# Inter-chunk attention term rebuilt as cross-chunk scores in place of a carried state, across PE, ACT, DVE and Pool

A Trainium2 kernel in raw Bass, reviewed for correctness before it was run.

## The reference

~~~python
import numpy as np
import jax
import jax.numpy as jnp
def _softmax(x, axis=-1):
    return jax.nn.softmax(x, axis=axis)
def _gelu(x):
    return jax.nn.gelu(x, approximate=True)
def _silu(x):
    return jax.nn.silu(x)
def _sigmoid(x):
    return jax.nn.sigmoid(x)
def _layernorm(x, axis=-1, eps=1e-05):
    m = jnp.mean(x, axis=axis, keepdims=True)
    v = jnp.var(x, axis=axis, keepdims=True)
    return (x - m) / jnp.sqrt(v + eps)
def _scatter_add(tgt, idx, src, axis=0):
    return tgt.at[idx].add(src)
def _segment_sum(src, seg, n):
    return jax.ops.segment_sum(src, seg, n)
kernel_name = 'mk_adaln_d1_jaxref_r8_8339ff'
def setup_inputs(seed: int=0):
    np.random.seed(seed)
    _w = jnp.asarray
    def _L0_attn_setup():
        import jax, jax.numpy as jnp
        import numpy as np
        from jax import lax
        H, KVH, D, CHUNK = (32, 8, 128, 128)
        ROPE_THETA = 10000.0
        RMS_EPS = 1e-05
        def _rope_tables(L):
            inv_freq = 1.0 / ROPE_THETA ** (jnp.arange(0, D, 2, dtype=jnp.float32) / D)
            ang = jnp.arange(L, dtype=jnp.float32)[:, None] * inv_freq
            cos = jnp.concatenate([jnp.cos(ang), jnp.cos(ang)], axis=-1)[:, None, :]
            sin = jnp.concatenate([jnp.sin(ang), jnp.sin(ang)], axis=-1)[:, None, :]
            return (cos, sin)
        def _apply_rope(x, cos, sin):
            half = D // 2
            rot = jnp.concatenate([-x[..., half:], x[..., :half]], axis=-1)
            return x * cos + rot * sin
        key = jax.random.key(seed)
        ks = jax.random.split(key, 10)
        B, L, HID = (1, 512, 512)
        s = lambda fan: 1.0 / np.sqrt(fan)
        return {'hidden_states': jax.random.normal(ks[0], (B, L, HID), jnp.float32), 'Wq': jax.random.normal(ks[1], (H * D, HID), jnp.float32) * s(HID), 'Wk': jax.random.normal(ks[2], (KVH * D, HID), jnp.float32) * s(HID), 'Wv': jax.random.normal(ks[3], (KVH * D, HID), jnp.float32) * s(HID), 'Wo': jax.random.normal(ks[4], (HID, H * D), jnp.float32) * s(H * D), 'Wg': jax.random.normal(ks[5], (H * D, HID), jnp.float32) * (s(HID) * 2 ** (-2.5)), 'Win': jax.random.normal(ks[6], (H, HID), jnp.float32) * s(HID), 'dt_bias': jnp.zeros((H,), jnp.float32), 'A_log_bias': jnp.log(jax.random.uniform(ks[7], (H,), jnp.float32, 1.0, 16.0)), 'gnorm_w': jnp.ones((D,), jnp.float32)}
    _L0_attn_in = _L0_attn_setup()
    def _L0_ffn_setup():
        import jax, jax.numpy as jnp
        import numpy as np
        HIDDEN = 512
        INTER = 1376
        key = jax.random.key(seed)
        k0, k1, k2, k3 = jax.random.split(key, 4)
        scale_h = 1.0 / np.sqrt(HIDDEN)
        scale_i = 1.0 / np.sqrt(INTER)
        return {'x': jax.random.normal(k0, (4, 32, HIDDEN), dtype=jnp.float32), 'w_gate': jax.random.normal(k1, (INTER, HIDDEN), dtype=jnp.float32) * scale_h, 'w_up': jax.random.normal(k2, (INTER, HIDDEN), dtype=jnp.float32) * scale_h, 'w_down': jax.random.normal(k3, (HIDDEN, INTER), dtype=jnp.float32) * scale_i}
    _L0_ffn_in = _L0_ffn_setup()
    _L0_c = _w((lambda *s: np.random.randn(*s).astype(np.float32) * 0.05)(4, 512))
    _L0_wmod = _w((lambda *s: np.random.randn(*s).astype(np.float32) * 0.05)(512, 6 * 512) * 512 ** (-0.5))
    _d = {'L0_attn_hidden_states': _L0_attn_in['hidden_states'], 'L0_attn_Wq': _L0_attn_in['Wq'], 'L0_attn_Wk': _L0_attn_in['Wk'], 'L0_attn_Wv': _L0_attn_in['Wv'], 'L0_attn_Wo': _L0_attn_in['Wo'], 'L0_attn_Wg': _L0_attn_in['Wg'], 'L0_attn_Win': _L0_attn_in['Win'], 'L0_attn_dt_bias': _L0_attn_in['dt_bias'], 'L0_attn_A_log_bias': _L0_attn_in['A_log_bias'], 'L0_attn_gnorm_w': _L0_attn_in['gnorm_w'], 'L0_ffn_w_gate': _L0_ffn_in['w_gate'], 'L0_ffn_w_up': _L0_ffn_in['w_up'], 'L0_ffn_w_down': _L0_ffn_in['w_down'], 'L0_c': _L0_c, 'L0_wmod': _L0_wmod}
    _x0 = _d['L0_attn_hidden_states']
    _d['L0_attn_hidden_states'] = jax.random.normal(jax.random.fold_in(jax.random.key(seed), 1), (4, 256, 512), dtype=_x0.dtype)
    del _x0
    return _d
def reference(L0_attn_hidden_states, L0_attn_Wq, L0_attn_Wk, L0_attn_Wv, L0_attn_Wo, L0_attn_Wg, L0_attn_Win, L0_attn_dt_bias, L0_attn_A_log_bias, L0_attn_gnorm_w, L0_ffn_w_gate, L0_ffn_w_up, L0_ffn_w_down, L0_c, L0_wmod):
    def _L0_attn_ref(hidden_states, Wq, Wk, Wv, Wo, Wg, Win, dt_bias, A_log_bias, gnorm_w):
        import jax, jax.numpy as jnp
        import numpy as np
        from jax import lax
        H, KVH, D, CHUNK = (32, 8, 128, 128)
        ROPE_THETA = 10000.0
        RMS_EPS = 1e-05
        def _rope_tables(L):
            inv_freq = 1.0 / ROPE_THETA ** (jnp.arange(0, D, 2, dtype=jnp.float32) / D)
            ang = jnp.arange(L, dtype=jnp.float32)[:, None] * inv_freq
            cos = jnp.concatenate([jnp.cos(ang), jnp.cos(ang)], axis=-1)[:, None, :]
            sin = jnp.concatenate([jnp.sin(ang), jnp.sin(ang)], axis=-1)[:, None, :]
            return (cos, sin)
        def _apply_rope(x, cos, sin):
            half = D // 2
            rot = jnp.concatenate([-x[..., half:], x[..., :half]], axis=-1)
            return x * cos + rot * sin
        B, L, HID = hidden_states.shape
        NC = L // CHUNK
        q = (hidden_states @ Wq.T).reshape(B, L, H, D)
        k = (hidden_states @ Wk.T).reshape(B, L, KVH, D)
        v = (hidden_states @ Wv.T).reshape(B, L, KVH, D)
        cos, sin = _rope_tables(L)
        q = _apply_rope(q, cos, sin)
        k = _apply_rope(k, cos, sin)
        k = jnp.repeat(k, H // KVH, axis=2)
        v = jnp.repeat(v, H // KVH, axis=2)
        dt = jax.nn.softplus(hidden_states @ Win.T + dt_bias)
        A = -jnp.exp(A_log_bias)
        g = dt * A
        def chunked(t):
            return t.transpose(0, 2, 1, 3).reshape(B, H, NC, CHUNK, D)
        qc, kc = (chunked(q), chunked(k))
        xc = chunked(v * dt[..., None])
        gc = g.transpose(0, 2, 1).reshape(B, H, NC, CHUNK)
        G = jnp.cumsum(gc, axis=-1)
        scores = jnp.einsum('bhnid,bhnjd->bhnij', qc, kc)
        idx = jnp.arange(CHUNK)
        causal = idx[:, None] >= idx[None, :]
        decay = jnp.where(causal, jnp.exp(G[..., :, None] - G[..., None, :]), 0.0)
        y_intra = jnp.einsum('bhnij,bhnjd->bhnid', scores * decay, xc)
        Glast = G[..., -1:]
        k_dec = kc * jnp.exp(Glast - G)[..., None]
        cstates = jnp.einsum('bhnjd,bhnje->bhnde', k_dec, xc)
        chunk_decay = jnp.exp(G[..., -1])
        def step(state, inp):
            dec, cs = inp
            return (state * dec + cs, state)
        init = jnp.zeros((B, H, D, D), hidden_states.dtype)
        _, prev = lax.scan(step, init, (chunk_decay.transpose(2, 0, 1)[..., None, None], cstates.transpose(2, 0, 1, 3, 4)))
        prev = prev.transpose(1, 2, 0, 3, 4)
        y_inter = jnp.einsum('bhnid,bhnde->bhnie', qc * jnp.exp(G)[..., None], prev)
        y = (y_intra + y_inter).reshape(B, H, L, D).transpose(0, 2, 1, 3)
        rms = jnp.sqrt(jnp.mean(jnp.square(y), axis=-1, keepdims=True) + RMS_EPS)
        y = y / rms * gnorm_w
        gate = (hidden_states @ Wg.T).reshape(B, L, H, D)
        y = y * (gate * jax.nn.sigmoid(gate))
        return y.reshape(B, L, H * D) @ Wo.T
    def _L0_ffn_ref(x, w_gate, w_up, w_down):
        import jax, jax.numpy as jnp
        import numpy as np
        HIDDEN = 512
        INTER = 1376
        gate = jax.nn.silu(jnp.einsum('bsh,ih->bsi', x, w_gate))
        up = jnp.einsum('bsh,ih->bsi', x, w_up)
        return jnp.einsum('bsi,hi->bsh', gate * up, w_down)
    x = L0_attn_hidden_states
    mod = (_silu(L0_c) @ L0_wmod).reshape(L0_c.shape[0], 6, 1, -1)
    sa, ca, ga, sb, cb, gb = (mod[:, 0], mod[:, 1], mod[:, 2], mod[:, 3], mod[:, 4], mod[:, 5])
    ga = (2 * (ga >= 0) - 1) * jnp.maximum(jnp.abs(ga), 0.25)
    gb = (2 * (gb >= 0) - 1) * jnp.maximum(jnp.abs(gb), 0.25)
    h = _layernorm(x, axis=-1) * (1 + ca) + sa
    x = x + ga * _L0_attn_ref(h, L0_attn_Wq, L0_attn_Wk, L0_attn_Wv, L0_attn_Wo, L0_attn_Wg, L0_attn_Win, L0_attn_dt_bias, L0_attn_A_log_bias, L0_attn_gnorm_w)
    h = _layernorm(x, axis=-1) * (1 + cb) + sb
    x = x + gb * _L0_ffn_ref(h, L0_ffn_w_gate, L0_ffn_w_up, L0_ffn_w_down)
    return x
_drawn_inputs = setup_inputs
def setup_inputs(seed=0):
    import zlib
    import numpy as np
    out = dict(_drawn_inputs(seed))
    spreads = {'L0_attn_dt_bias': (0.0, 0.1), 'L0_attn_gnorm_w': (1.0, 0.2)}
    factors = {}
    for name, (base, spread) in spreads.items():
        noise = np.random.default_rng([zlib.crc32(name.encode()), seed]).standard_normal(out[name].shape)
        drawn = base * np.exp(spread * noise) if base else spread * noise
        out[name] = jnp.asarray(drawn.astype(out[name].dtype))
    for name, factor in factors.items():
        out[name] = (out[name] * factor).astype(out[name].dtype)
    return out
~~~

## The kernel before

This version passed the check below.

Parts that the change does not touch are left out, as marked.

~~~python
from contextlib import ExitStack
import concourse.bass as bass
from concourse import mybir
ALU = mybir.AluOpType
ACT = mybir.ActivationFunctionType
F32 = mybir.dt.float32
F32R = mybir.dt.float32r
P = 128
B, L, HID = 4, 256, 512
H, KVH, D = 32, 8, 128
CHUNK = 128
INTER = 1376
EPS = 1e-5
GRP = H // KVH
KT = HID // P
NT = B * L // P
CPB = L // CHUNK
IT = -(-INTER // P)
HALF = B * L // 2
assert CHUNK == P and D == P and CPB == 2 and HALF == 512 and GRP == 4 and NT == 8
C_ID, C_COST, C_SINT, C_COS, C_SIN, C_TRI, C_END = 0, 128, 384, 640, 896, 1152, 1280
EXP_CAP = 1e18
MASKED = -1e30
POOL_TILES = 7
SERIES, INNER = (13, 11, 9, 7, 5, 3), 3
CHAIN_ABS = 3
CHAIN_SQUARE = CHAIN_ABS + 4
CHAIN_G = CHAIN_SQUARE + 1 + len(SERIES) + 4
CHAIN_DIFF = CHAIN_G + 1
CHAIN_END = CHAIN_DIFF + 1
GUARD_END = 4
SA, CA, GA, SB, CB, GB = range(6)
# ... lines 33 to 40 left out
def build(nc, x_in, cT_in, wmod_in, wq_in, wg_in, wkv_in, wo_in, win_in, rows_in, gnorm_in,
          wgu_in, wd_in, cst_in, out):
    modrow = nc.dram_tensor("modrow", (2, B * HID), F32, kind="Internal").ap()
    gT_dram = nc.dram_tensor("gT_dram", (H, B * L), F32, kind="Internal").ap()
    with ExitStack() as outer:
        def sb(name, shape, dt=F32):
            return outer.enter_context(nc.sbuf_tensor(name, shape, dt))
# ... lines 48 to 63 left out
class Norm:
    def __init__(self, ctx, nc, tag, rows, x1, hT_hi, hT_lo, shift, scale, ident, banks,
                 in_place, hf, rows_given=False):
        def sb(name, shape, dt=F32):
            return ctx.enter_context(nc.sbuf_tensor(name + tag, shape, dt))
        def sem(name):
            return ctx.enter_context(nc.semaphore(name + tag))
# ... lines 71 to 119 left out
    def tensor_turn(self, pe, t):
        pe.wait_ge(self.xn_done, t + 1)
        if t >= len(self.ps):
            pe.wait_ge(self.hf_done, t - len(self.ps) + 1)
        for k in range(KT):
            last = self.nc.tensor.transpose(self.bank(t)[:, k], self.xn_of(t)[:, k * P:(k + 1) * P],
                                            self.ident)
        last.then_inc(self.turned, 1)
    def scalar_modulate(self, act, t):
# ... lines 129 to 136 left out
        last.then_inc(self.hf_done, 1)
    def vector_split(self, dve, t, with_lo=True):
        hi, lo = self.hT_hi[:, :, t * P:(t + 1) * P], self.hT_lo[:, :, t * P:(t + 1) * P]
        dve.wait_ge(self.hf_done, t + 1)
        split_hi(self.nc.vector, hi, self.hf[:, t % self.hf_slots]).then_inc(self.hi_done, 1)
        if with_lo:
            dve.wait_ge(self.hi_done, t + 1)
            split_lo(self.nc.vector, lo, self.hf[:, t % self.hf_slots], hi).then_inc(self.lo_done, 1)
    def pool_split_lo(self, pool, t):
        hi, lo = self.hT_hi[:, :, t * P:(t + 1) * P], self.hT_lo[:, :, t * P:(t + 1) * P]
        pool.wait_ge(self.hi_done, t + 1)
        split_lo(self.nc.gpsimd, lo, self.hf[:, t % self.hf_slots], hi).then_inc(self.lo_done, 1)
def block_attention(nc, cst, x1, hT_hi, hT_lo, tok, modT, gnorm, ident, modrow, gT_dram,
                    x_in, cT_in, wmod_in, wq_in, wg_in, wkv_in, wo_in, win_in, rows_in,
                    gnorm_in, cst_in, wgu_in, norm_rows, raw_pair):
    with ExitStack() as ctx:
        def sb(name, shape, dt=F32):
            return ctx.enter_context(nc.sbuf_tensor(name, shape, dt))
        def ps(name):
            return ctx.enter_context(nc.psum_tensor(name, [P, HALF], F32))
        def sem(name):
            return ctx.enter_context(nc.semaphore(name))
# ... lines 159 to 163 left out
        raw_kv, raw_o = raw_pair, sb("raw_o", [P, GRP, HID])
        qT = sb("qT", [P, 2, GRP, HALF])
        sg = sb("sg", [P, 2, GRP, HALF])
        dec = sb("dec", [P, 2, GRP, CPB, CHUNK])
        v_hi, v_lo = sb("v_hi", [P, 2, CPB, D], F32R), sb("v_lo", [P, 2, CPB, D], F32R)
        kT = sb("kT", [P, 2, CPB * CHUNK])
        qe = sb("qe", [P, 2, GRP, CHUNK])
        scal = sb("scal", [P, NT, 3, GRP])
        kr = sb("kr", [P, CPB, D])
        v = sb("v", [P, CPB, D])
        vw = sb("vw", [P, GRP, D])
        state = sb("state", [P, GRP, D])
        work = sb("work", [P, GRP, CHUNK])
        prob, z = work, work
        sq = work[:].rearrange("p h i -> p (h i)")
        prob_hi, prob_lo = (sb(n, [P, GRP, CHUNK], F32R) for n in ("prob_hi", "prob_lo"))
        sq_hi, sq_lo = sb("sq_hi", [P, HALF], F32R), sb("sq_lo", [P, HALF], F32R)
        rms = sb("rms", [P, HALF])
# ... lines 182 to 184 left out
        k_cos, k_sin = (q_cos[:, i * CPB * D:(i + 1) * CPB * D].rearrange("p (c d) -> p c d", c=CPB)
                        for i in range(2))
        prob_tail = sig[:].rearrange("p (h i) -> p h i", h=GRP)
        ones = sb("ones_r", [P, P], F32R)
        eps_col = sb("eps_col", [P, 1])
        future = sb("future", [P, CHUNK])
        ps_q, ps_g, ps_kv, ps_s, ps_y, ps_st, ps_ss, ps_o = (
            ps(n) for n in ("ps_q", "ps_gt", "ps_kv", "ps_s", "ps_y", "ps_st", "ps_ss", "ps_o"))
        silu_c = sb("silu_c", [P, KT * B])
        win, win_hi, win_lo = (w[:].rearrange("p (k h) -> p k h", k=KT) for w in (q_cos, sq_hi, sq_lo))
        rows = vw[:, 1, 0:2 * H].rearrange("p (r h) -> p r h", r=2)
        rate = vw[:, 1, 2 * H:3 * H]
        cT, sig_c = (vw[:, 2, i * KT * B:(i + 1) * KT * B] for i in range(2))
        z1, za, zs, zs2, zq, gdec = (
            raw_o[:, i // 2, i % 2 * NT * H:(i % 2 + 1) * NT * H].rearrange("p (t h) -> p t h", h=H)
            for i in range(6))
        zT = gT = [sq[0:H], rms[0:H]]
        tri = state[:, 0]
        hf = dec[:, 1].rearrange("p (s h) c i -> p s (h c) i", s=2)
        wmod = {SA: qT[:, 1], CA: sg[:, 1]}
        mod_rows = sg[0:B, 0, 0:2]
        ps_rows = {SA: ps_q[0:B], CA: ps_g[0:B]}
        ps_modT = ps_o[:, 0:2 * KT * B].rearrange("p (m k b) -> p m k b", m=2, k=KT)
        ps_z, ps_glast = (ps_o[:, i * NT * H:(i + 1) * NT * H].rearrange("p (t h) -> p t h", h=H)
                          for i in range(2))
        ps_zT = ps_gT = [ps_st, ps_ss]
        wmod[GA] = raw_o
        wmod[GB] = [raw_kv[:, 0:2].rearrange("p k d -> p (k d)"),
                    raw_kv[:, 2:4].rearrange("p k d -> p (k d)"),
                    raw_q[:].rearrange("p k d -> p (k d)"), raw_g[:].rearrange("p k d -> p (k d)")]
        wmod[CB], wmod[SB] = qT[:, 0], sg[:, 0]
        late_rows = dec[0:B, 0].rearrange("p h c i -> p (h c i)")\
            .rearrange("p (m n) -> p m n", m=2)
        gates = [q_sin[0:B], tok[0:B].rearrange("p t r h -> p (t r h)")[:, 0:HID]]
        gmag = q_cos[0:B]
        ps_rows.update({GA: ps_q[0:B], GB: ps_g[0:B], SB: ps_kv[0:B], CB: ps_q[0:B]})
        ps_late_modT = ps_q[:, 0:2 * KT * B].rearrange("p (m k b) -> p m k b", m=2, k=KT)
        grow, x_again = raw_o, [qT[:, 0], sg[:, 0]]
        norm = Norm(ctx, nc, "1", norm_rows, x1, hT_hi, hT_lo, modT[:, 0], modT[:, 1], ident,
                    [ps_s, ps_y, ps_st, ps_ss], True, hf)
        norm2 = Norm(ctx, nc, "2", norm_rows, x1, None, None, None, None, None, None, True, None)
        cosT = cst[:, C_COST:C_COST + L].unsqueeze(1).broadcast_to([P, 2, L])
        sinT = cst[:, C_SINT:C_SINT + L].unsqueeze(1).broadcast_to([P, 2, L])
        cos_k = cst[:, C_COS:C_COS + L].rearrange("p (c d) -> p c d", c=CPB)
        sin_k = cst[:, C_SIN:C_SIN + L].rearrange("p (c d) -> p c d", c=CPB)
        wh_loaded = sem("wh_loaded")
# ... lines 231 to 239 left out
        q_ready = sem("q_ready")
        g_ready = sem("g_ready")
        kv_ready = sem("kv_ready")
        kt_ready = sem("kt_ready")
        s_ready = sem("s_ready")
        y_ready = sem("y_ready")
        st_ready = sem("st_ready")
        ss_ready = sem("ss_ready")
        o_ready = sem("o_ready")
        swap_done = sem("swap_done")
        qsin_done = sem("qsin_done")
        qcos_done = sem("qcos_done")
        rope_done = sem("rope_done")
# ... lines 253 to 259 left out
        v_done = sem("v_done")
        kT_done = sem("kT_done")
        scal_done = sem("scal_done")
        expg_done = sem("expg_done")
        mask_done = sem("mask_done")
        dec_done = sem("dec_done")
        vw_done = sem("vw_done")
        qe_done = sem("qe_done")
        state_done = sem("state_done")
        prob_done = sem("prob_done")
        phi_done = sem("phi_done")
        plo_done = sem("plo_done")
        vlo_done = sem("vlo_done")
        sq_done = sem("sq_done")
        sqhi_done = sem("sqhi_done")
# ... lines 275 to 316 left out
        block = ctx.enter_context(nc.Block())
        def rows_of(t):
            return slice(t % 4 * P, t % 4 * P + P)
        def group_slice(g, b, size):
# ... lines 321 to 340 left out
        def _(sp):
            def load_mod(m):
# ... lines 343 to 345 left out
                else:
                    sp.dma_start(wmod[m][:], wmod_in[m]).then_inc(mod_loaded[m], 16)
            def load_head(g, j, first=False):
                if not first:
                    sp.wait_ge(wh_split, g * 4 + j)
# ... lines 351 to 426 left out
        def _(pe):
# ... lines 428 to 478 left out
            def mod_row(m):
                pe.wait_ge(mod_loaded[m], 16 * KT if m == GB else 16)
                for k in range(KT):
                    last = nc.tensor.matmul(ps_rows[m], silu_c[:, k * B:(k + 1) * B], weights(m, k),
# ... lines 483 to 524 left out
            for t in range(1, 6):
                norm.tensor_turn(pe, t)
            pe.wait_ge(norm.lo_done, CPB)
            kv_batch(0, -1)
            norm.tensor_turn(pe, 6)
# ... lines 530 to 546 left out
            def scores(g, t):
                b, c, half = t // 2, t % 2, t // 4
                pe.wait_ge(kT_done, g * 4 + (b + 1))
                pe.wait_ge(rope_done, g * 8 + (4 * half + 4))
                nc.tensor.matmul(ps_s[:].rearrange("p (h i) -> p h i", h=GRP),
                                 kT[:, b % 2, c * P:(c + 1) * P], qT[:, half, :, rows_of(t)],
                                 start=True, stop=True).then_inc(s_ready, 1)
            def y_product(g, t):
                b, c = t // 2, t % 2
                if c == 1:
                    pe.wait_ge(qe_done, g * 4 + (b + 1))
                    pe.wait_ge(state_done, g * 4 + (b + 1))
                    for h in range(GRP):
                        nc.tensor.matmul(ps_y[:, h * P:(h + 1) * P], state[:, h], qe[:, b % 2, h],
                                         start=h == 0, stop=False)
                pe.wait_ge(vlo_done, g * 4 + (b + 1))
                pe.wait_ge(plo_done, g * 8 + (t + 1))
                p_hi, p_lo = (p[:].rearrange("p h i -> p (h i)") for p in (prob_hi, prob_lo))
                three_products(nc.tensor, ps_y[:], v_hi[:, b % 2, c], v_lo[:, b % 2, c], p_hi, p_lo,
                               c == 0, True).then_inc(y_ready, 1)
            def chunk_state(g, b):
                pe.wait_ge(vw_done, g * 4 + (b + 1))
                nc.tensor.matmul(ps_st[:].rearrange("p (h e) -> p h e", h=GRP), kr[:, 0],
                                 vw[:], start=True, stop=True).then_inc(st_ready, 1)
            def square_sum(g, t):
                pe.wait_ge(sqhi_done, g * 8 + (t + 1))
                nc.tensor.matmul(ps_ss[:], ones[:], sq_hi[:], start=True, stop=False)
                pe.wait_ge(sqlo_done, g * 8 + (t + 1))
                nc.tensor.matmul(ps_ss[:], ones[:], sq_lo[:], start=False, stop=True)\
                    .then_inc(ss_ready, 1)
            def step(g, t, project, next_batch, next_group):
                b, c = t // 2, t % 2
                scores(g, t)
                if project:
                    q_block(g, t)
                out_product(g, t)
                if c == 1 and next_batch:
                    k_turn(g, b)
                y_product(g, t)
                if c == 0:
                    chunk_state(g, b)
                if project:
                    g_block(g, t, 0, KT - 1)
                square_sum(g, t)
                if project:
                    g_block(g, t, KT - 1, KT)
                if c == 0 and next_batch:
                    kv_batch(g, b)
            def tail(g, t):
# ... lines 596 to 598 left out
                    mod_row(GA)
                    out_product(g, t)
                if c == 1:
                    pe.wait_ge(prob_done, g * 8 + (t + 1))
                y_product(g, t)
                if c == 0:
                    chunk_state(g, b)
                    scores(g, t + 1)
                if t == 4:
                    kv_batch(g, b)
                else:
                    pe.wait_ge(lnss_done, g * 8 + t)
                if t == 5:
# ... lines 612 to 628 left out
        def _(act):
            def swap(g, t, first=False):
                act.wait_ge(q_ready, g * 8 + (t + 5))
                if not first:
                    act.wait_ge(rope_done, g * 8 + (t + 4))
                nc.scalar.activation(q_sin[0:64], ps_q[64:128, :], ACT.Copy)
                nc.scalar.activation(q_sin[64:128], ps_q[0:64, :], ACT.Copy).then_inc(swap_done, 1)
            def exp_gate(g, t):
                act.wait_ge(g_ready, g * 8 + (t + 5))
                nc.scalar.activation(sig[:], ps_g[:], ACT.Exp, scale=-1.0).then_inc(esig_done, 1)
            def sigmoid(g, t):
                act.wait_ge(cap_done, g * 8 + (t + 5))
                nc.scalar.activation(sig[:], sig[:], ACT.Ln, bias=1.0).then_inc(lsig_done, 1)
                act.wait_ge(lsig_done, g * 8 + (t + 5))
                nc.scalar.activation(sig[:], sig[:], ACT.Exp, scale=-1.0).then_inc(sig_done, 1)
            def exp_g(g, b):
                par = (b + 1) % 2
                act.wait_ge(dec_loaded, g * 64 + 16 * (b + 2))
                nc.scalar.activation(qe[:, par], dec[:, par, :, 1], ACT.Exp).then_inc(expg_done, 1)
            def decays(g, t):
                bn, c = t // 2 % B, t % 2
                if c == 0:
                    act.wait_ge(mask_done, g * 4 + (t // 2 + 1))
                    act.wait_ge(scal_done, g * 4 + (t // 2 + 1))
                for h in range(GRP):
                    cell = dec[:, bn % 2, h, c]
                    last = nc.scalar.activation(cell, cell, ACT.Exp,
                                                bias=scal[:, bn * CPB + c, 0, h:h + 1])
                last.then_inc(dec_done, 1)
            def copy_v(g, b):
                act.wait_ge(kv_ready, g * 4 + (b + 2))
                if b >= 0:
                    act.wait_ge(vw_done, g * 4 + (b + 1))
                ps_v = ps_kv[:].rearrange("p (c d) -> p c d", c=CPB)[:, :, D:2 * D]
                nc.scalar.activation(v[:], ps_v, ACT.Copy)
                nc.scalar.activation(v_hi[:, (b + 1) % 2], ps_v, ACT.Copy).then_inc(v_done, 1)
            def copy_kT(g, b):
                act.wait_ge(kt_ready, g * 4 + (b + 2))
                nc.scalar.activation(kT[:, (b + 1) % 2], ps_kv[:, 0:CPB * P], ACT.Copy)\
                    .then_inc(kT_done, 1)
            nc.scalar.preload_act_table_set("natural_log_exp_and_others")
            act.dma_start(ident, cst_in[:, C_ID:C_COST]).then_inc(cst_loaded, 16)
            act.dma_start(tri, cst_in[:, C_TRI:C_END]).then_inc(small_loaded, 16)
            act.dma_start(win, win_in).then_inc(small_loaded, 16)
            act.dma_start(rows, rows_in.partition_broadcast(P)).then_inc(small_loaded, 16)
            act.dma_start(gnorm[:], gnorm_in).then_inc(small_loaded, 16)
            act.wait_ge(c_loaded, 16)
            nc.scalar.activation(sig_c, cT, ACT.Exp, scale=-1.0).then_inc(sigc_done, 1)
            norm.scalar_rstd(act, 0)
            for i, m in enumerate((SA, CA)):
                act.wait_ge(rows_ready, i + 1)
                nc.scalar.activation(mod_rows[:, i], ps_rows[m], ACT.Copy).then_inc(rows_copied, 1)
            act.wait_ge(small_loaded, 64)
            nc.scalar.activation(rate, rows[:, 1], ACT.Exp).then_inc(rate_done, 1)
            act.wait_ge(modT_done, 2)
            for t in range(NT):
# ... lines 685 to 687 left out
            for t in range(-4, 0):
# ... lines 689 to 694 left out
                if t == -2:
                    for i in range(2):
                        act.wait_ge(gT_ready, i + 1)
                        nc.scalar.activation(gT[i], ps_gT[i][0:H], ACT.Copy).then_inc(gT_copied, 1)
                        if i == 0:
                            act.wait_ge(cum_ready, 1)
# ... lines 701 to 705 left out
                if t == -4:
                    copy_kT(0, -1)
                    for i in range(2):
                        act.wait_ge(zT_ready, i + 1)
                        nc.scalar.activation(zT[i], ps_zT[i][0:H], ACT.Copy).then_inc(zT_copied, 1)
                    act.wait_ge(chain, CHAIN_ABS)
                    nc.scalar.activation(za, za, ACT.Exp, scale=-1.0).then_inc(exp_done, 1)
                if t == -2:
                    act.wait_ge(chain, CHAIN_DIFF)
                    nc.scalar.activation(zs, zs, ACT.Exp).then_inc(exp_done, 1)
            act.wait_ge(gT_stored, 32)
            act.wait_ge(ones_done, 1)
            def squares(g, t, tail=False):
                if tail:
                    act.wait_ge(zlo_done, g * 8 + (t + 1))
                act.wait_ge(y_ready, g * 8 + (t + 1))
                nc.scalar.activation(sq, ps_y[:], ACT.Square).then_inc(sq_done, 1)
                nc.scalar.activation(sq_hi[:], ps_y[:], ACT.Square).then_inc(sqhi_done, 1)
            def copy_state(g, b):
                act.wait_ge(st_ready, g * 4 + (b + 1))
                nc.scalar.activation(state[:].rearrange("p h e -> p (h e)"), ps_st[:], ACT.Copy)\
                    .then_inc(state_done, 1)
            def inverse_rms(g, t):
                act.wait_ge(ss_ready, g * 8 + (t + 1))
                nc.scalar.activation(rms[:], ps_ss[:], ACT.Ln, bias=eps_col[:], scale=1.0 / D)\
                    .then_inc(lnss_done, 1)
                act.wait_ge(lnss_done, g * 8 + (t + 1))
                nc.scalar.activation(rms[:], rms[:], ACT.Exp, scale=-0.5).then_inc(rms_done, 1)
            def split_prob_hi(g, t):
                act.wait_ge(prob_done, g * 8 + (t + 1))
                nc.scalar.activation(prob_hi[:], prob[:], ACT.Copy).then_inc(phi_done, 1)
            def split_z_hi(g, t):
                act.wait_ge(z_done, g * 8 + (t + 1))
                nc.scalar.activation(z_hi[:], z[:], ACT.Copy).then_inc(zhi_done, 1)
            def step(g, t, project, next_batch, next_group):
                b, c = t // 2, t % 2
                split_prob_hi(g, t)
                swap(g, t)
                squares(g, t)
                if c == 0:
                    copy_state(g, b)
                else:
                    copy_kT(g, b)
                decays(g, t + 1)
                inverse_rms(g, t)
                exp_gate(g, t)
                split_z_hi(g, t)
                sigmoid(g, t)
# ... lines 754 to 756 left out
            def tail(g, t):
                b, c = t // 2, t % 2
                if c == 0:
                    decays(g, t + 1)
                squares(g, t, True)
                if t == 5:
                    copy_kT(g, b)
                    decays(g, t + 1)
                if c == 0:
                    copy_state(g, b)
                if t == 4:
                    copy_v(g, b)
                    exp_g(g, b)
                inverse_rms(g, t)
                act.wait_ge(o_ready, g * 8 + (t + 1))
                split_z_hi(g, t)
# ... lines 773 to 781 left out
        def _(dve):
# ... lines 783 to 789 left out
            def split_head_lo_q(g, j):
                split_lo(nc.vector, wq_lo[:, j], raw_q[:], wq_hi[:, j]).then_inc(wh_split, 1)
            def split_head(g, j):
                split_head_hi(g, j)
# ... lines 794 to 798 left out
            def split_kv_lo(g):
                dve.wait_ge(kv_hi_done, g + 1)
                split_lo(nc.vector, wkv_lo[:], raw_kv[:], wkv_hi[:]).then_inc(kv_split, 1)
            def split_o_hi(g):
                dve.wait_ge(wo_loaded, g * 16 + 16)
                split_hi(nc.vector, wo_hi[:], raw_o[:]).then_inc(wo_hi_done, 1)
            def split_o_lo(g):
                dve.wait_ge(wo_hi_done, g + 1)
                split_lo(nc.vector, wo_lo[:], raw_o[:], wo_hi[:]).then_inc(wo_split, 1)
            def copy_scalars(g, b, first=False):
                t0 = (b + 1) % B * CPB
                if first:
                    dve.wait_ge(chain, CHAIN_END)
                nc.vector.tensor_copy(scal[:, t0:t0 + CPB],
                                      tok[:, t0:t0 + CPB, :, group_slice(g, b, GRP)])\
                    .then_inc(scal_done, 1)
            def rotate_k(g, b, t=0):
                ps_k = ps_kv[:].rearrange("p (c d) -> p c d", c=CPB)
                dve.wait_ge(v_done, g * 4 + (b + 2))
                if b >= 0:
                    dve.wait_ge(rope_done, g * 8 + min(t + 4, NT))
                nc.vector.tensor_tensor(k_cos, ps_k[:, :, 0:D], cos_k, ALU.mult)
                nc.vector.tensor_tensor(k_sin[:, :, 0:64], ps_k[:, :, 64:128], sin_k[:, :, 0:64],
                                        ALU.mult)
                nc.vector.tensor_tensor(k_sin[:, :, 64:128], ps_k[:, :, 0:64], sin_k[:, :, 64:128],
                                        ALU.mult).then_inc(kparts_done, 1)
                dve.wait_ge(kparts_done, g * 4 + (b + 2))
                nc.vector.tensor_tensor(kr[:], k_cos, k_sin, ALU.add)\
# ... lines 827 to 834 left out
            def rotate_q_add(g, t):
# ... lines 836 to 838 left out
                nc.vector.tensor_tensor(qT[:, half, j], q_cos[:], q_sin[:], ALU.add)\
                    .then_inc(rope_done, 1)
            def cap(g, t):
                dve.wait_ge(esig_done, g * 8 + (t + 5))
                nc.vector.tensor_scalar(sig[:], sig[:], EXP_CAP, None, ALU.min).then_inc(cap_done, 1)
            def gate(g, t):
                half, j = (t // 4 + 1) % 2, t % 4
                dve.wait_ge(sig_done, g * 8 + (t + 5))
                nc.vector.scalar_tensor_tensor(sg[:, half, j], ps_g[:], gnorm[:], sig[:],
                                               ALU.mult, ALU.mult).then_inc(sg_done, 1)
            def add_out(g, t):
                dve.wait_ge(o_ready, g * 8 + (t + 1))
# ... lines 851 to 945 left out
            for t in range(4, NT):
                norm.vector_split(dve, t, False)
                if t == 4:
                    dve.wait_ge(small_loaded, 64)
                    split_hi(nc.vector, win_hi, win).then_inc(win_split, 1)
                    dve.wait_ge(win_split, 1)
                    split_lo(nc.vector, win_lo, win, win_hi).then_inc(win_split, 1)
            dve.wait_ge(tables_loaded, 16)
            dve.wait_ge(win_split, 2)
            rotate_k(0, -1)
            for t in range(-4, 0):
# ... lines 957 to 963 left out
                if t == -1:
                    dve.wait_ge(expg_done, 1)
                    dve.wait_ge(future_done, 2)
                    cells = dec[:, 0].rearrange("p h c i -> p (h c) i")
# ... lines 968 to 988 left out
            dve.wait_ge(zeros_done, 1)
            def probabilities(g, t, tail=False):
                b, c = t // 2, t % 2
                early = tail and t > 4
# ... lines 993 to 1000 left out
                dve.wait_ge(dec_done, g * 8 + (t + 1))
                for h in range(GRP):
                    last = nc.vector.scalar_tensor_tensor(
                        dest[:, h], ps_s[:, h * P:(h + 1) * P], scal[:, t, 1, h:h + 1],
                        dec[:, b % 2, h, c], ALU.mult, ALU.mult)
                last.then_inc(prob_done, 1)
            def split_prob_lo(g, t, tail=False):
                if tail:
                    dve.wait_ge(prob_done, g * 8 + (t + 1))
                    split_hi(nc.vector, prob_hi[:], prob_tail).then_inc(phi_done, 1)
                dve.wait_ge(phi_done, g * 8 + (t + 1))
                split_lo(nc.vector, prob_lo[:], prob_tail if tail else prob[:], prob_hi[:])\
                    .then_inc(plo_done, 1)
            def gated_y(g, t):
                half = t // 4
                dve.wait_ge(sqhi_done, g * 8 + (t + 1))
                split_lo(nc.vector, sq_lo[:], sq, sq_hi[:]).then_inc(sqlo_done, 1)
                dve.wait_ge(sqlo_done, g * 8 + (t + 1))
                dve.wait_ge(sg_done, g * 8 + (4 * half + 4))
                nc.vector.tensor_tensor(z[:], ps_y[:].rearrange("p (h i) -> p h i", h=GRP),
                                        sg[:, half, :, rows_of(t)], ALU.mult).then_inc(zz_done, 1)
            def normed_z(g, t):
                dve.wait_ge(zz_done, g * 8 + (t + 1))
                dve.wait_ge(rms_done, g * 8 + (t + 1))
                nc.vector.tensor_tensor(z[:], z[:], rms[:].rearrange("p (h i) -> p h i", h=GRP),
                                        ALU.mult).then_inc(z_done, 1)
            def split_z_lo(g, t):
                dve.wait_ge(zhi_done, g * 8 + (t + 2))
                split_lo(nc.vector, z_lo[:], z[:], z_hi[:]).then_inc(zlo_done, 1)
            def step(g, t, project, next_batch, next_group):
                b, c = t // 2, t % 2
                heads, keys = next_group and 1 <= t <= GRP, next_group and t == GRP + 1
                probabilities(g, t)
                if c == 1:
                    rotate_k(g, b, t)
                gate(g, t - 1)
                split_prob_lo(g, t)
                rotate_q_cos(g, t)
                if heads:
                    split_head_hi(g + 1, t - 1)
                if keys:
                    split_kv_hi(g + 1)
                rotate_q_add(g, t)
                add_out(g, t)
                gated_y(g, t)
# ... lines 1046 to 1060 left out
            def tail(g, t):
                b, c = t // 2, t % 2
                if t == 4:
                    gate(g, t - 1)
                    probabilities(g, t, True)
                    split_prob_lo(g, t, True)
                    add_out(g, t)
                    guard_gate(0)
                gated_y(g, t)
                if t == 4:
                    copy_scalars(g, b)
                if t < NT - 1 and t != 5:
                    probabilities(g, t + 1, True)
                    split_prob_lo(g, t + 1, True)
                if t == 4:
                    dve.wait_ge(guard, GUARD_END)
# ... lines 1077 to 1113 left out
        def _(pool):
            def mask(g, b):
                cells = dec[:, (b + 1) % 2].rearrange("p h c i -> p (h c) i")
                pool.wait_ge(expg_done, g * 4 + (b + 2))
                nc.gpsimd.tensor_tensor(cells, cells,
                                        future[:].unsqueeze(1).broadcast_to([P, GRP * CPB, CHUNK]),
                                        ALU.add).then_inc(mask_done, 1)
            def rotate_q_sin(g, t):
                pool.wait_ge(swap_done, g * 8 + (t + 5))
                q2 = q_sin[:].rearrange("p (b i) -> p b i", b=2)
                nc.gpsimd.tensor_tensor(q2, q2, sinT, ALU.mult).then_inc(qsin_done, 1)
            def weigh_v(g, b):
                bn = (b + 1) % B
                pool.wait_ge(v_done, g * 4 + (b + 2))
                split_lo(nc.gpsimd, v_lo[:, bn % 2], v[:], v_hi[:, bn % 2]).then_inc(vlo_done, 1)
                pool.wait_ge(scal_done, g * 4 + (b + 2))
                nc.gpsimd.tensor_tensor(
                    vw[:], v[:, 0].unsqueeze(1).broadcast_to([P, GRP, D]),
                    scal[:, bn * CPB, 2].unsqueeze(2).broadcast_to([P, GRP, D]), ALU.mult)\
                    .then_inc(vw_done, 1)
            def weigh_q(g, b):
                bn = (b + 1) % B
                pool.wait_ge(rope_done, g * 8 + (4 * ((b + 1) // 2) + 4))
                at = (bn % 2 * CPB + 1) * P
                nc.gpsimd.tensor_tensor(qe[:, bn % 2], qe[:, bn % 2], qT[:, bn // 2, :, at:at + P],
                                        ALU.mult).then_inc(qe_done, 1)
            nc.gpsimd.memset(eps_col[:], EPS)
            nc.gpsimd.memset(future[:], 0.0).then_inc(future_done, 1)
            nc.gpsimd.memset(ones[:].bitcast(F32), 1.0).then_inc(ones_done, 1)
            nc.gpsimd.memset(wo_hi[:].bitcast(F32), 0.0)
            nc.gpsimd.memset(wo_lo[:].bitcast(F32), 0.0).then_inc(wo_split, 1)
            nc.gpsimd.memset(z_hi[:].bitcast(F32), 0.0).then_inc(zhi_done, 1)
            nc.gpsimd.memset(z_lo[:].bitcast(F32), 0.0).then_inc(zlo_done, 1)
            pool.wait_ge(future_done, 1)
            nc.gpsimd.affine_select(out=future[:], in_=future[:], compare_op=ALU.is_ge, fill=MASKED,
                                    base=0, pattern=[[1, CHUNK]], channel_multiplier=-1)\
                .then_inc(future_done, 1)
            for t in range(NT):
                norm.pool_split_lo(pool, t)
            pool.wait_ge(tables_loaded, 16)
            for t in range(-4, 0):
                rotate_q_sin(0, t)
                if t == -4:
                    pool.wait_ge(norm.turned, NT)
                    nc.gpsimd.memset(x1[:], 0.0).then_inc(zeros_done, 1)
            weigh_v(0, -1)
            def step(g, t, project, next_batch, next_group):
                b, c = t // 2, t % 2
                if project:
                    rotate_q_sin(g, t)
                if c == 1 and next_batch:
                    weigh_v(g, b)
                if c == 0:
                    weigh_q(g, b - 1)
                    if next_batch:
                        mask(g, b)
            def tail(g, t):
                if t < NT - 1:
                    step(g, t, False, t < NT - 2, False)
            groups(pool, step, tail)
            def scale_tile(t):
                pool.wait_ge(sums_done, KVH * NT - (NT - 1) + t + 1)
                scale_sum(nc.gpsimd, 0, t)
            pool.wait_ge(ga_loaded, 16)
            for t in range(5):
                scale_tile(t)
# ... lines 1180 to 1186 left out
def block_ffn(nc, x1, hT_hi, hT_lo, modT, ident, modrow, wgu_in, wd_in, out, norm_rows,
              raw_pair):
    with ExitStack() as both:
        def sb2(name, shape, dt=F32):
            return both.enter_context(nc.sbuf_tensor(name, shape, dt))
        a_hi, a_lo = sb2("a_hi", [P, IT, B * L], F32R), sb2("a_lo", [P, IT, B * L], F32R)
        EARLY, MORE = 4, 4
# ... lines 1194 to 1197 left out
        d_loaded = both.enter_context(nc.semaphore("d_loaded"))
        dm_loaded = both.enter_context(nc.semaphore("dm_loaded"))
        gb_loaded = both.enter_context(nc.semaphore("gb_loaded"))
        with ExitStack() as ctx:
            def sb(name, shape, dt=F32):
                return ctx.enter_context(nc.sbuf_tensor(name, shape, dt))
            def sem(name):
                return ctx.enter_context(nc.semaphore(name))
# ... lines 1206 to 1208 left out
            norm = Norm(ctx, nc, "2b", norm_rows, x1, hT_hi, hT_lo, modT[:, 2], modT[:, 3], ident,
                        [ctx.enter_context(nc.psum_tensor(f"ps_ln{i}", [P, HID], F32))
                         for i in range(4)], False, sb("hf", [P, 3, KT, P]), True)
            ps_g = [ctx.enter_context(nc.psum_tensor(f"ps_fg{i}", [P, HALF], F32)) for i in range(2)]
            ps_u = [ctx.enter_context(nc.psum_tensor(f"ps_fu{i}", [P, HALF], F32)) for i in range(2)]
# ... lines 1214 to 1231 left out
            @block.gpsimd
            def _(pool):
                pool.wait_ge(whi_done, 1)
                split_lo(nc.gpsimd, w_lo[:, 0], raw[0][:], w_hi[:, 0]).then_inc(w_split, 1)
            @block.sync
            def _(sp):
# ... lines 1238 to 1250 left out
                for i, dest in enumerate((raw_gu, raw_pair)):
# ... lines 1252 to 1254 left out
                    sp.dma_start(dest[:].rearrange("p (m k) n -> p m (k n)", m=2),
                                 wd_in[at:at + 2].rearrange("k p n -> p k n")).then_inc(dm_loaded, 16)
            @block.tensor
            def _(pe):
# ... lines 1259 to 1337 left out
        with ExitStack() as ctx:
            def sb(name, shape, dt=F32):
                return ctx.enter_context(nc.sbuf_tensor(name, shape, dt))
            def sem(name):
                return ctx.enter_context(nc.semaphore(name))
            OLD = KT * B * L // HID
# ... lines 1344 to 1347 left out
            ps_d = [ctx.enter_context(nc.psum_tensor(f"ps_d{i}", [P, HID], F32)) for i in range(2)]
# ... lines 1349 to 1432 left out
def kernel(L0_attn_hidden_states, L0_attn_Wq, L0_attn_Wk, L0_attn_Wv, L0_attn_Wo, L0_attn_Wg,
# ... lines 1434 to 1464 left out
    args = {name: nc.dram_tensor(name, a.shape, F32, kind="ExternalInput").ap()
            for name, a in arrays.items()}
    out = nc.dram_tensor("out", (NT, P, HID), F32, kind="ExternalOutput").ap()
# ... lines 1468 to 1471 left out
~~~

## The change

With two chunks per batch, only chunk 1 receives an inter-chunk term. The change therefore drops the per-head state matrix and computes that term as decayed scores of chunk 1's queries against chunk 0's keys. PE forms `ps_x` from `kT` and `qT`. DVE scales it by `scal[:, t, 2]` and `expg` into `cross`, and one 512-column matmul against `v` opens the `ps_y` accumulation. This removes the Pool work on `vw` and `qe`, the ACT copy of `state` and four small matmuls, and saves some SBUF.

~~~diff
--- before.py
+++ after.py
@@ -166,14 +166,13 @@
         sg = sb("sg", [P, 2, GRP, HALF])
         dec = sb("dec", [P, 2, GRP, CPB, CHUNK])
         v_hi, v_lo = sb("v_hi", [P, 2, CPB, D], F32R), sb("v_lo", [P, 2, CPB, D], F32R)
         kT = sb("kT", [P, 2, CPB * CHUNK])
-        qe = sb("qe", [P, 2, GRP, CHUNK])
+        expg = sb("expg", [P, GRP, CHUNK])
         scal = sb("scal", [P, NT, 3, GRP])
         kr = sb("kr", [P, CPB, D])
-        v = sb("v", [P, CPB, D])
-        vw = sb("vw", [P, GRP, D])
-        state = sb("state", [P, GRP, D])
+        v = sb("v", [P, 2, CPB, D])
+        cross = sb("cross", [P, GRP, CHUNK])
         work = sb("work", [P, GRP, CHUNK])
         prob, z = work, work
         sq = work[:].rearrange("p h i -> p (h i)")
         prob_hi, prob_lo = (sb(n, [P, GRP, CHUNK], F32R) for n in ("prob_hi", "prob_lo"))
@@ -187,28 +186,28 @@
         prob_tail = sig[:].rearrange("p (h i) -> p h i", h=GRP)
         ones = sb("ones_r", [P, P], F32R)
         eps_col = sb("eps_col", [P, 1])
         future = sb("future", [P, CHUNK])
-        ps_q, ps_g, ps_kv, ps_s, ps_y, ps_st, ps_ss, ps_o = (
-            ps(n) for n in ("ps_q", "ps_gt", "ps_kv", "ps_s", "ps_y", "ps_st", "ps_ss", "ps_o"))
+        ps_q, ps_g, ps_kv, ps_s, ps_y, ps_x, ps_ss, ps_o = (
+            ps(n) for n in ("ps_q", "ps_gt", "ps_kv", "ps_s", "ps_y", "ps_x", "ps_ss", "ps_o"))
         silu_c = sb("silu_c", [P, KT * B])
         win, win_hi, win_lo = (w[:].rearrange("p (k h) -> p k h", k=KT) for w in (q_cos, sq_hi, sq_lo))
-        rows = vw[:, 1, 0:2 * H].rearrange("p (r h) -> p r h", r=2)
-        rate = vw[:, 1, 2 * H:3 * H]
-        cT, sig_c = (vw[:, 2, i * KT * B:(i + 1) * KT * B] for i in range(2))
+        rows = cross[:, 1, 0:2 * H].rearrange("p (r h) -> p r h", r=2)
+        rate = cross[:, 1, 2 * H:3 * H]
+        cT, sig_c = (cross[:, 2, i * KT * B:(i + 1) * KT * B] for i in range(2))
         z1, za, zs, zs2, zq, gdec = (
             raw_o[:, i // 2, i % 2 * NT * H:(i % 2 + 1) * NT * H].rearrange("p (t h) -> p t h", h=H)
             for i in range(6))
         zT = gT = [sq[0:H], rms[0:H]]
-        tri = state[:, 0]
+        tri = cross[:, 0]
         hf = dec[:, 1].rearrange("p (s h) c i -> p s (h c) i", s=2)
         wmod = {SA: qT[:, 1], CA: sg[:, 1]}
         mod_rows = sg[0:B, 0, 0:2]
         ps_rows = {SA: ps_q[0:B], CA: ps_g[0:B]}
         ps_modT = ps_o[:, 0:2 * KT * B].rearrange("p (m k b) -> p m k b", m=2, k=KT)
         ps_z, ps_glast = (ps_o[:, i * NT * H:(i + 1) * NT * H].rearrange("p (t h) -> p t h", h=H)
                           for i in range(2))
-        ps_zT = ps_gT = [ps_st, ps_ss]
+        ps_zT = ps_gT = [ps_x, ps_ss]
         wmod[GA] = raw_o
         wmod[GB] = [raw_kv[:, 0:2].rearrange("p k d -> p (k d)"),
                     raw_kv[:, 2:4].rearrange("p k d -> p (k d)"),
                     raw_q[:].rearrange("p k d -> p (k d)"), raw_g[:].rearrange("p k d -> p (k d)")]
@@ -220,9 +219,9 @@
         ps_rows.update({GA: ps_q[0:B], GB: ps_g[0:B], SB: ps_kv[0:B], CB: ps_q[0:B]})
         ps_late_modT = ps_q[:, 0:2 * KT * B].rearrange("p (m k b) -> p m k b", m=2, k=KT)
         grow, x_again = raw_o, [qT[:, 0], sg[:, 0]]
         norm = Norm(ctx, nc, "1", norm_rows, x1, hT_hi, hT_lo, modT[:, 0], modT[:, 1], ident,
-                    [ps_s, ps_y, ps_st, ps_ss], True, hf)
+                    [ps_s, ps_y, ps_x, ps_ss], True, hf)
         norm2 = Norm(ctx, nc, "2", norm_rows, x1, None, None, None, None, None, None, True, None)
         cosT = cst[:, C_COST:C_COST + L].unsqueeze(1).broadcast_to([P, 2, L])
         sinT = cst[:, C_SINT:C_SINT + L].unsqueeze(1).broadcast_to([P, 2, L])
         cos_k = cst[:, C_COS:C_COS + L].rearrange("p (c d) -> p c d", c=CPB)
@@ -242,9 +241,9 @@
         kv_ready = sem("kv_ready")
         kt_ready = sem("kt_ready")
         s_ready = sem("s_ready")
         y_ready = sem("y_ready")
-        st_ready = sem("st_ready")
+        x_ready = sem("x_ready")
         ss_ready = sem("ss_ready")
         o_ready = sem("o_ready")
         swap_done = sem("swap_done")
         qsin_done = sem("qsin_done")
@@ -262,11 +261,9 @@
         scal_done = sem("scal_done")
         expg_done = sem("expg_done")
         mask_done = sem("mask_done")
         dec_done = sem("dec_done")
-        vw_done = sem("vw_done")
-        qe_done = sem("qe_done")
-        state_done = sem("state_done")
+        cross_done = sem("cross_done")
         prob_done = sem("prob_done")
         phi_done = sem("phi_done")
         plo_done = sem("plo_done")
         vlo_done = sem("vlo_done")
@@ -553,22 +550,21 @@
                                  start=True, stop=True).then_inc(s_ready, 1)
             def y_product(g, t):
                 b, c = t // 2, t % 2
                 if c == 1:
-                    pe.wait_ge(qe_done, g * 4 + (b + 1))
-                    pe.wait_ge(state_done, g * 4 + (b + 1))
-                    for h in range(GRP):
-                        nc.tensor.matmul(ps_y[:, h * P:(h + 1) * P], state[:, h], qe[:, b % 2, h],
-                                         start=h == 0, stop=False)
+                    pe.wait_ge(cross_done, g * 4 + (b + 1))
+                    nc.tensor.matmul(ps_y[:], v[:, b % 2, 0], cross[:].rearrange("p h i -> p (h i)"),
+                                     start=True, stop=False)
                 pe.wait_ge(vlo_done, g * 4 + (b + 1))
                 pe.wait_ge(plo_done, g * 8 + (t + 1))
                 p_hi, p_lo = (p[:].rearrange("p h i -> p (h i)") for p in (prob_hi, prob_lo))
                 three_products(nc.tensor, ps_y[:], v_hi[:, b % 2, c], v_lo[:, b % 2, c], p_hi, p_lo,
                                c == 0, True).then_inc(y_ready, 1)
-            def chunk_state(g, b):
-                pe.wait_ge(vw_done, g * 4 + (b + 1))
-                nc.tensor.matmul(ps_st[:].rearrange("p (h e) -> p h e", h=GRP), kr[:, 0],
-                                 vw[:], start=True, stop=True).then_inc(st_ready, 1)
+            def cross_scores(g, t):
+                b, half = t // 2, t // 4
+                nc.tensor.matmul(ps_x[:].rearrange("p (h i) -> p h i", h=GRP),
+                                 kT[:, b % 2, 0:P], qT[:, half, :, rows_of(t + 1)],
+                                 start=True, stop=True).then_inc(x_ready, 1)
             def square_sum(g, t):
                 pe.wait_ge(sqhi_done, g * 8 + (t + 1))
                 nc.tensor.matmul(ps_ss[:], ones[:], sq_hi[:], start=True, stop=False)
                 pe.wait_ge(sqlo_done, g * 8 + (t + 1))
@@ -576,16 +572,16 @@
                     .then_inc(ss_ready, 1)
             def step(g, t, project, next_batch, next_group):
                 b, c = t // 2, t % 2
                 scores(g, t)
+                if c == 0:
+                    cross_scores(g, t)
                 if project:
                     q_block(g, t)
                 out_product(g, t)
                 if c == 1 and next_batch:
                     k_turn(g, b)
                 y_product(g, t)
-                if c == 0:
-                    chunk_state(g, b)
                 if project:
                     g_block(g, t, 0, KT - 1)
                 square_sum(g, t)
                 if project:
@@ -601,9 +597,9 @@
                 if c == 1:
                     pe.wait_ge(prob_done, g * 8 + (t + 1))
                 y_product(g, t)
                 if c == 0:
-                    chunk_state(g, b)
+                    cross_scores(g, t)
                     scores(g, t + 1)
                 if t == 4:
                     kv_batch(g, b)
                 else:
@@ -643,9 +639,11 @@
                 nc.scalar.activation(sig[:], sig[:], ACT.Exp, scale=-1.0).then_inc(sig_done, 1)
             def exp_g(g, b):
                 par = (b + 1) % 2
                 act.wait_ge(dec_loaded, g * 64 + 16 * (b + 2))
-                nc.scalar.activation(qe[:, par], dec[:, par, :, 1], ACT.Exp).then_inc(expg_done, 1)
+                if b >= 0:
+                    act.wait_ge(cross_done, g * 4 + (b + 1))
+                nc.scalar.activation(expg[:], dec[:, par, :, 1], ACT.Exp).then_inc(expg_done, 1)
             def decays(g, t):
                 bn, c = t // 2 % B, t % 2
                 if c == 0:
                     act.wait_ge(mask_done, g * 4 + (t // 2 + 1))
@@ -656,12 +654,10 @@
                                                 bias=scal[:, bn * CPB + c, 0, h:h + 1])
                 last.then_inc(dec_done, 1)
             def copy_v(g, b):
                 act.wait_ge(kv_ready, g * 4 + (b + 2))
-                if b >= 0:
-                    act.wait_ge(vw_done, g * 4 + (b + 1))
                 ps_v = ps_kv[:].rearrange("p (c d) -> p c d", c=CPB)[:, :, D:2 * D]
-                nc.scalar.activation(v[:], ps_v, ACT.Copy)
+                nc.scalar.activation(v[:, (b + 1) % 2], ps_v, ACT.Copy)
                 nc.scalar.activation(v_hi[:, (b + 1) % 2], ps_v, ACT.Copy).then_inc(v_done, 1)
             def copy_kT(g, b):
                 act.wait_ge(kt_ready, g * 4 + (b + 2))
                 nc.scalar.activation(kT[:, (b + 1) % 2], ps_kv[:, 0:CPB * P], ACT.Copy)\
@@ -720,12 +716,8 @@
                     act.wait_ge(zlo_done, g * 8 + (t + 1))
                 act.wait_ge(y_ready, g * 8 + (t + 1))
                 nc.scalar.activation(sq, ps_y[:], ACT.Square).then_inc(sq_done, 1)
                 nc.scalar.activation(sq_hi[:], ps_y[:], ACT.Square).then_inc(sqhi_done, 1)
-            def copy_state(g, b):
-                act.wait_ge(st_ready, g * 4 + (b + 1))
-                nc.scalar.activation(state[:].rearrange("p h e -> p (h e)"), ps_st[:], ACT.Copy)\
-                    .then_inc(state_done, 1)
             def inverse_rms(g, t):
                 act.wait_ge(ss_ready, g * 8 + (t + 1))
                 nc.scalar.activation(rms[:], ps_ss[:], ACT.Ln, bias=eps_col[:], scale=1.0 / D)\
                     .then_inc(lnss_done, 1)
@@ -741,11 +733,9 @@
                 b, c = t // 2, t % 2
                 split_prob_hi(g, t)
                 swap(g, t)
                 squares(g, t)
-                if c == 0:
-                    copy_state(g, b)
-                else:
+                if c == 1:
                     copy_kT(g, b)
                 decays(g, t + 1)
                 inverse_rms(g, t)
                 exp_gate(g, t)
@@ -761,10 +751,8 @@
                 squares(g, t, True)
                 if t == 5:
                     copy_kT(g, b)
                     decays(g, t + 1)
-                if c == 0:
-                    copy_state(g, b)
                 if t == 4:
                     copy_v(g, b)
                     exp_g(g, b)
                 inverse_rms(g, t)
@@ -1003,8 +991,17 @@
                     last = nc.vector.scalar_tensor_tensor(
                         dest[:, h], ps_s[:, h * P:(h + 1) * P], scal[:, t, 1, h:h + 1],
                         dec[:, b % 2, h, c], ALU.mult, ALU.mult)
                 last.then_inc(prob_done, 1)
+            def cross_probabilities(g, t):
+                b = t // 2
+                dve.wait_ge(x_ready, g * 4 + (b + 1))
+                dve.wait_ge(expg_done, g * 4 + (b + 1))
+                for h in range(GRP):
+                    last = nc.vector.scalar_tensor_tensor(
+                        cross[:, h], ps_x[:, h * P:(h + 1) * P], scal[:, t, 2, h:h + 1],
+                        expg[:, h], ALU.mult, ALU.mult)
+                last.then_inc(cross_done, 1)
             def split_prob_lo(g, t, tail=False):
                 if tail:
                     dve.wait_ge(prob_done, g * 8 + (t + 1))
                     split_hi(nc.vector, prob_hi[:], prob_tail).then_inc(phi_done, 1)
@@ -1035,8 +1032,10 @@
                     rotate_k(g, b, t)
                 gate(g, t - 1)
                 split_prob_lo(g, t)
                 rotate_q_cos(g, t)
+                if c == 0:
+                    cross_probabilities(g, t)
                 if heads:
                     split_head_hi(g + 1, t - 1)
                 if keys:
                     split_kv_hi(g + 1)
@@ -1066,8 +1065,10 @@
                     split_prob_lo(g, t, True)
                     add_out(g, t)
                     guard_gate(0)
                 gated_y(g, t)
+                if c == 0:
+                    cross_probabilities(g, t)
                 if t == 4:
                     copy_scalars(g, b)
                 if t < NT - 1 and t != 5:
                     probabilities(g, t + 1, True)
@@ -1121,23 +1122,13 @@
             def rotate_q_sin(g, t):
                 pool.wait_ge(swap_done, g * 8 + (t + 5))
                 q2 = q_sin[:].rearrange("p (b i) -> p b i", b=2)
                 nc.gpsimd.tensor_tensor(q2, q2, sinT, ALU.mult).then_inc(qsin_done, 1)
-            def weigh_v(g, b):
+            def split_v_lo(g, b):
                 bn = (b + 1) % B
                 pool.wait_ge(v_done, g * 4 + (b + 2))
-                split_lo(nc.gpsimd, v_lo[:, bn % 2], v[:], v_hi[:, bn % 2]).then_inc(vlo_done, 1)
-                pool.wait_ge(scal_done, g * 4 + (b + 2))
-                nc.gpsimd.tensor_tensor(
-                    vw[:], v[:, 0].unsqueeze(1).broadcast_to([P, GRP, D]),
-                    scal[:, bn * CPB, 2].unsqueeze(2).broadcast_to([P, GRP, D]), ALU.mult)\
-                    .then_inc(vw_done, 1)
-            def weigh_q(g, b):
-                bn = (b + 1) % B
-                pool.wait_ge(rope_done, g * 8 + (4 * ((b + 1) // 2) + 4))
-                at = (bn % 2 * CPB + 1) * P
-                nc.gpsimd.tensor_tensor(qe[:, bn % 2], qe[:, bn % 2], qT[:, bn // 2, :, at:at + P],
-                                        ALU.mult).then_inc(qe_done, 1)
+                split_lo(nc.gpsimd, v_lo[:, bn % 2], v[:, bn % 2], v_hi[:, bn % 2])\
+                    .then_inc(vlo_done, 1)
             nc.gpsimd.memset(eps_col[:], EPS)
             nc.gpsimd.memset(future[:], 0.0).then_inc(future_done, 1)
             nc.gpsimd.memset(ones[:].bitcast(F32), 1.0).then_inc(ones_done, 1)
             nc.gpsimd.memset(wo_hi[:].bitcast(F32), 0.0)
@@ -1155,19 +1146,17 @@
                 rotate_q_sin(0, t)
                 if t == -4:
                     pool.wait_ge(norm.turned, NT)
                     nc.gpsimd.memset(x1[:], 0.0).then_inc(zeros_done, 1)
-            weigh_v(0, -1)
+            split_v_lo(0, -1)
             def step(g, t, project, next_batch, next_group):
                 b, c = t // 2, t % 2
                 if project:
                     rotate_q_sin(g, t)
                 if c == 1 and next_batch:
-                    weigh_v(g, b)
-                if c == 0:
-                    weigh_q(g, b - 1)
-                    if next_batch:
-                        mask(g, b)
+                    split_v_lo(g, b)
+                if c == 0 and next_batch:
+                    mask(g, b)
             def tail(g, t):
                 if t < NT - 1:
                     step(g, t, False, t < NT - 2, False)
             groups(pool, step, tail)
~~~

## The check

The check is the build for the chip, then a run in the instruction-level simulator with its race detector on. The run must end, and the outputs must be finite and agree with the reference within bounds. The ways it can end:

A. it passes
B. a data race: two accesses to the same memory (SBUF, PSUM or DRAM) that nothing orders, a PSUM bank conflict among them
C. a semaphore race: a wait that different increments can meet, or an increment or clear that is not ordered with a wait and can change what the wait sees
D. deadlock or hang: instructions wait on each other for ever, whether the build finds the cycle, the simulator stops, or the run times out
E. NaN or inf turns up in an output or on the way
F. wrong values: finite, but they differ from the reference by more than the check allows
G. a read of memory that was never written or still holds another tile's data, or an access out of bounds
H. the build refuses the kernel: no space, an operand or instruction that the hardware rules do not allow, or a check of the builder such as low-precision accumulation
I. the chip stops the program with an error

## The review, before the run

**Algebra and layout.** The old term was q·exp(G_i) times Σ_j k_j·(scal2_j·v_j). The new one is Σ_j (q_i·k_j)·scal2_j·exp(G_i)·v_j, which is the same sum. `kT[:, b % 2, 0:P]` as stationary operand gives `ps_x[j, (h i)]`. `scal[:, t, 2, h:h+1]` with t even is chunk 0's column, as in the old `scal[:, bn * CPB, 2]`. The product `v[:, b % 2, 0]`ᵀ·`cross` lands as [e, (h i)], matching `v_hi` and `p_hi`. `rows_of(t + 1)` stays in the same half because t is even.

**`cross` (single slot).** DVE writes it and PE reads it in `y_product` at c == 1 behind `pe.wait_ge(cross_done, g * 4 + (b + 1))`. The next write waits for `x_ready`. PE raises that in the next `cross_scores`, after the `y_product` that read `cross`.
- Early aliases: `tri` is at index 0, `rows` and `rate` at 1, `cT` and `sig_c` at 2, so they are disjoint. PE's use of `tri` precedes the first `x_ready`. The visible Pool code never touches them.

**`ps_x`.** `cross_scores` of batch b+1 follows `y_product(2b+1)`, which waited for `cross_done` of batch b. The same holds across groups and in the tail.
- First use follows the ACT copy of `ps_gT[0]`. `scores(0, 0)` waits for `rope_done` 4, which needs the swap of t = -1, after the copies at t == -2 in ACT order. The old `vw_done` path is not needed, although the exact swap line is not shown.

**`expg` (was two slots, now one).** `exp_g(g, b)` waits for `cross_done` g*4+b+1 before overwriting. DVE waits for `expg_done` g*4+b+1. The initial call gives 1, and `exp_g(g, 3)` gives 4(g+1)+1 for the next group.

**`v` (now two slots).** `copy_v(g, b)` rewrites the slot of batch b-1. `kv_ready` comes from `kv_batch` at the end of step 2b, after `y_product(2b-1)`. That product had waited for `vlo_done`, so Pool's read is over too. The c == 0 product of the same batch already waited for `vlo_done`, so PE's read of `v` is ordered after ACT's write.

**`ps_y` after losing `state_done`.** In a full step, c == 1 writes `ps_y` after `out_product`, which consumes z of t-1. That z needs `gated_y` and both squares. In the tail, `prob_done` g*8+t+1 follows `gated_y(t-1)`, which waited for `sqhi_done`. Both readers are covered.

**`qT`, `kT`, `kr`.** `cross_scores` has no wait of its own, but `scores(g, t)` precedes it with `kT_done` and `rope_done`, where the latter covers all four heads. Rewrites of `qT` and `kT` depend on later PE work. `kr` loses a reader.

**`scal` read after write on DVE.** `probabilities(g, t)` waits for `dec_done`, which ACT raises after `scal_done`. `cross_probabilities` comes later on DVE in both step and tail.

**Cycles.** The new edge is ACT `exp_g` → DVE `cross_probabilities` → PE `cross_scores`. In tail t = 4, ACT finishes `squares` first, so `gated_y(4)` can run. PE issues `cross_scores` before `kv_batch`. DVE then raises `cross_done` g*4+3 without needing `inverse_rms(4)`. At t = 6 `expg_done` g*4+4 comes from tail 4. Each of the 32 batches has exactly one `x_ready`, `expg_done` and `cross_done`.

**Operands, space, numerics.** The DVE instruction has one PSUM tensor input. The matmul is 512 fp32 columns in one bank, and `start=True` covers the whole bank before the F32R products with `start=False`. SBUF per partition changes by −9 KiB + 6 KiB. exp(G) can only underflow to zero.

**Least trusted.** The tail handover of the single `expg` slot, where ACT now waits on DVE, and omitted Sync lines that could have relied on removed ordering. The reload of `qT[:, 0]` needs ordering after `cross_scores(7, 2)`; any wait on `scores(7, 3)` or later supplies it.

Chances: A 0.87, B 0.04, C 0.01, D 0.03, E 0.01, F 0.02, G 0.01, H 0.01, I 0.00.

Forecast: A.

## The result

The version passed the check. It also gave the right result on a Trainium2 chip.

## Why

The simulator run with its race detector passed, and a Trainium2 chip gave the right result. No run with a part left out is shown, so each "would" below is reasoned from the code and not run.

**The identity.** `CPB` is 2, so chunk 1 receives state from chunk 0 only. The sum can then be regrouped as `(q_i·k_j)·scal2_j·exp(G_i)·v_j`. `cross` carries j on partitions and (h, i) along the free dimension. One matmul against `v[:, b % 2, 0]` therefore serves all four heads. With `CPB` above 2 the same code would not do: it pairs only chunk 1's queries with chunk 0's keys.

**`v` needs two slots.** Pool's product of `v` into `vw` is gone; the late reader of `v` is now PE in `y_product` at c == 1. The next batch's `kv_batch(g, b)` is issued at the end of the preceding c == 0 step, so `copy_v` can run before that read. It writes `v[:, (b + 1) % 2]`, the other slot. With one slot it would overwrite chunk 0's values before use.

The cross matmul stands before the `vlo_done` wait of its own call. Its read of `v` is ordered by the same-valued wait, `pe.wait_ge(vlo_done, g * 4 + (b + 1))`, in the c == 0 call of the same batch. Pool raises that after `v_done`.

**`expg` has one slot.** `act.wait_ge(cross_done, g * 4 + (b + 1))` holds ACT until DVE has read the old values. The initial call makes `expg_done` 1, so batch 0 of group 0 waits for 1, which is already met.

In the tail at t = 4, b is 2. DVE runs `gated_y`, then `cross_probabilities`. ACT runs `squares`, then `exp_g`, which waits for `cross_done` at g*4 + 3. Without that wait nothing visible would order the two accesses to `expg` there. A wait for b + 2 would deadlock. DVE's next `cross_probabilities` needs the `expg_done` value that this same `exp_g` raises.

Moving `exp_g` ahead of `squares` would also deadlock. DVE's `gated_y`, which precedes `cross_probabilities`, needs `sqhi_done`.

**`ps_x` and `cross`.** The next `cross_scores` comes after `y_product(2b + 1)` in PE order. That call waited for `cross_done`, so DVE's reads of the bank are over. DVE rewrites `cross` only after the next `x_ready`, which PE raises later than the matmul that read `cross`.

**`ps_y` without `state_done`.** In a full step, `cross_done` does not cover the previous tile's readers of `ps_y`, because DVE runs `cross_probabilities` before `gated_y`. ACT's two squares are covered on PE by `square_sum`, through its waits on `sqhi_done` and `sqlo_done`. DVE's multiply into `z` must be covered by a wait in a body that is left out, that of `out_product` or of `k_turn`, whose input `kr` DVE writes after that multiply. The old version depended on this too, since `state_done` came from ACT and said nothing of DVE. In the tail, `pe.wait_ge(prob_done, g * 8 + (t + 1))` covers both readers.

**Operands.** The first cross matmul has `start=True` over all 512 columns. The products that follow at c == 1 pass `c == 0`, false, as their start flag, so they add to it. `scalar_tensor_tensor` takes one PSUM tensor, `ps_x`. The other inputs are in SBUF.

**Not settled.** The left-out Sync lines that reload `qT[:, 0]`, the bodies of `out_product` and `k_turn` and the place of `exp_g` in the full step are vouched for by the passing runs alone. No numerical margin and no timing is shown.

## On a chip

The check counts a PSUM bank conflict, two engines on one bank with nothing to order them, among its data races, and the version passed it. The Trainium skill's page on PSUM says such a collision raises an error and mostly returns wrong data to readers. Here the chip run gave the right result, and the code orders the visible accesses to `ps_x` and `ps_y` by semaphores, apart from DVE's multiply in the full step, whose covering wait is not printed.

## The review in hindsight

The forecast was right. The deciding step was pairing each removed wait with what replaces it. For `vw_done` in `copy_v` that was the second `v` slot together with "`kv_ready` comes from `kv_batch` at the end of step 2b, after `y_product(2b-1)`". For the single `expg` slot it was counting `cross_done` g*4+3 in the tail and checking that DVE reaches it without `inverse_rms(4)`.

One step was thinner than it looked. For `ps_y` in the full step the review wrote that `out_product` "consumes z of t-1" and that this z "needs `gated_y` and both squares", without marking that the wait is in lines not printed. The visible waits in `square_sum` already cover ACT's two squares. DVE's multiply rests on an unprinted body, that of `out_product` or of `k_turn`, and the earlier passing version rested on one as well. Naming that would have closed the point better. The conclusion holds.

## What to carry to other kernels

When a change removes a semaphore, list every access that its wait ordered, including accesses to other buffers that it covered by program order, and name the wait that covers each one now. When a buffer goes from two slots to one, count the new wait's value and check that the holder can reach it without anything the waiter issues later. When a new consumer reads a buffer later than the old one did, check whether the next producer already runs in between; here that is why `v` gained a slot.
